# A change to a kernel

A Trainium2 kernel in raw Bass. Each change is traced through the code before it is run; then its result is given, and at the end why.

## The inputs

From the reference program:

~~~python
kernel_name = 'mk_adaln_d2_jaxref_r8_5ba522'
~~~

The reference program's inputs, by name, type and shape:

~~~text
L0_attn_x: float32 [2, 1024, 128]
L0_attn_w_qkv: float32 [384, 128]
L0_attn_b_qkv: float32 [384]
L0_attn_w_lepe: float32 [128, 1, 3]
L0_attn_b_lepe: float32 [128]
L0_ffn_wqkv: float32 [2, 128, 1536]
L0_ffn_q_scale: float32 [2, 64]
L0_ffn_k_scale: float32 [2, 64]
L0_ffn_wo: float32 [2, 512, 128]
L0_ffn_ln_g: float32 [2, 128]
L0_ffn_ln_b: float32 [2, 128]
L0_ffn_w1: float32 [2, 128, 682]
L0_ffn_b1: float32 [2, 682]
L0_ffn_w2: float32 [2, 341, 128]
L0_ffn_b2: float32 [2, 128]
L0_c: float32 [2, 128]
L0_wmod: float32 [128, 768]
L1_attn_Wq: float32 [128, 128]
L1_attn_bq: float32 [128]
L1_attn_Wk: float32 [128, 128]
L1_attn_bk: float32 [128]
L1_attn_Wv: float32 [128, 128]
L1_attn_bv: float32 [128]
L1_attn_gamma: float32 [128]
L1_attn_beta: float32 [128]
L1_ffn_Wg: float32 [4, 128, 4]
L1_ffn_bg: float32 [4, 4]
L1_ffn_W1: float32 [4, 128, 512]
L1_ffn_b1: float32 [4, 512]
L1_ffn_W2: float32 [4, 512, 128]
L1_ffn_b2: float32 [4, 128]
L1_c: float32 [2, 128]
L1_wmod: float32 [128, 768]
~~~

## The kernel

This version passes the check below. Parts that the changes do not touch are left out, as marked.

~~~python
from contextlib import ExitStack, contextmanager
import numpy as np
import concourse.bass as bass
import concourse.mybir as mybir
F32 = mybir.dt.float32
BF16 = mybir.dt.bfloat16
F32R = mybir.dt.float32r
I32 = mybir.dt.int32
RSQRT_BITS = float(0x5F3759DF)
ALU = mybir.AluOpType
ACT = mybir.ActivationFunctionType
AX = mybir.AxisListType
P = 128
BATCH, SEQ, DIM = 2, 1024, 128
TOK = BATCH * SEQ
CHUNK = 512
CHUNKS = TOK // CHUNK
TILES = TOK // P
SEQ_TILES = SEQ // P
EPS = 1e-5
HEADS, HEAD_DIM = 16, 8
GROUP = 4
GROUPS = HEADS // GROUP
UNITS = GROUPS * BATCH
# ... lines 25 to 27 left out
RING = 3
DEPTH, W_HEADS, W_DIM, WINDOW, HID = 2, 8, 64, 64, 341
INNER = W_HEADS * W_DIM
# ... lines 31 to 34 left out
MASKED = -1e37
# ... lines 36 to 40 left out
def low_part(dve, dst, src, high):
    return dve.tensor_tensor(dst, src, high.bitcast(F32), ALU.subtract)
def matmul_split(pe, out, w_high, w_low, x_high, x_low, start=True, stop=True):
    pe.matmul(out, w_high, x_high, start=start, stop=False)
    pe.matmul(out, w_high, x_low, start=False, stop=False)
    return pe.matmul(out, w_low, x_high, start=False, stop=stop)
# ... lines 47 to 54 left out
    half = np.arange(0, HEAD_DIM, 2, dtype=f)
# ... lines 56 to 61 left out
    half = np.arange(0, W_DIM, 2, dtype=f)
# ... lines 63 to 77 left out
    band = np.where((j >= q) & (j <= q + WINDOW), 0.0, MASKED).astype(f)
    first = np.where((np.arange(P)[:, None] < WINDOW) & (j < WINDOW), f(MASKED), band).astype(f)
    c["band"] = np.stack([np.tile(band, (1, 2)), np.tile(first, (1, 2))], 1)
# ... lines 81 to 84 left out
def sems(nc, *names):
    return [nc.alloc_semaphore(n) for n in names]
@contextmanager
def scope(nc):
    before = nc.snapshot_sems()
    yield
    nc.clear_and_free_semaphores(nc.allocated_since(before))
    nc.all_engine_barrier()
# ... lines 93 to 98 left out
    c_in, w_in, ident_in, loaded, silu, mods, exps, chain = sems(
        nc, "c_loaded", "wmod_loaded", "identity_loaded", "residents_loaded", "silu_ready", "mod_ready", "exp_ready",
        "mod_chain")
    ctx = ExitStack()
# ... lines 103 to 108 left out
        block = ctx.enter_context(nc.Block())
        @block.sync
        def _(sp):
            sp.dma_start(k.c[:, :], A["c"]).then_inc(c_in, 16)
            for l in range(2):
                sp.dma_start(w[:, l, :], A[f"wmod{l}"]).then_inc(w_in, 16)
            sp.dma_start(k.ident[:, :], A["identity"]).then_inc(ident_in, 16)
            sp.dma_start(k.ones_mean[:, :], A["ones_mean"]).then_inc(loaded, 16)
            sp.wait_ge(loaded, 32)
        @block.scalar
        def _(act):
            act.dma_start(k.x[:, :], A["x"]).then_inc(loaded, 16)
            act.wait_ge(c_in, 16)
            act.activation(e[:, :], k.c[:, :], ACT.Exp, scale=-1.0).then_inc(exps, 1)
        @block.tensor
        def _(pe):
            pe.wait_ge(w_in, 32)
            pe.wait_ge(silu, 1)
            for l in range(2):
                for m in range(PARTS):
                    last = pe.matmul(ps[:, l, m, :], w[:, l, m * DIM:(m + 1) * DIM],
                                     s[:, l * BATCH:(l + 1) * BATCH], start=True, stop=True)
            last.then_inc(mods, 1)
# ... lines 132 to 153 left out
LN_SEMS = ("mean", "centred", "squared", "var", "rooted", "inverse", "spread", "scaled", "shifted")
def layer_norm(nc, k, tag, src, dst, scale, shift, residual=None, names=sems, aside=None):
    mean, centred, squared, var, rooted, inverse, spread, scaled, shifted = names(nc, *(f"{tag}_{n}" for n in LN_SEMS))
    ctx = ExitStack()
# ... lines 158 to 162 left out
        at = [slice(c * CHUNK, (c + 1) * CHUNK) for c in range(CHUNKS)]
# ... lines 164 to 166 left out
        block = ctx.enter_context(nc.Block())
# ... lines 168 to 173 left out
            def variance(c):
                pe.wait_ge(squared, c + 1)
                if c >= 2:
                    pe.wait_ge(rooted, c - 1)
                for t in range(4):
                    i = 4 * c + t
                    last = pe.matmul(var_bank[c][:, t:t + 1], sq[:, i * P:(i + 1) * P], k.ones_mean[:, 0:1],
                                     start=True, stop=True)
                last.then_inc(var, 1)
            def spread_inverse(c):
                pe.wait_ge(inverse, c + 1)
                for t in range(4):
                    i = 4 * c + t
                    last = pe.matmul(spread_bank[c][:, t * P:(t + 1) * P], inv[:, i:i + 1].broadcast_to([P, P]),
                                     k.ident[:, :], start=True, stop=True)
                last.then_inc(spread, 1)
# ... lines 190 to 196 left out
            def square(c):
                act.wait_ge(centred, c + 1)
                act.activation(sq[:, at[c]], d[:, at[c]], ACT.Square).then_inc(squared, 1)
            def root(c):
                act.wait_ge(var, c + 1)
                act.activation(dev[:, tiles[c]], var_bank[c], ACT.Sqrt, bias=k.eps[:, 0:1]).then_inc(rooted, 1)
            def add_shift(c):
                act.wait_ge(scaled, c + 1)
                act.activation(dst[:, at[c]], d[:, at[c]], ACT.Identity, bias=shift(c * CHUNK // SEQ))\
                   .then_inc(shifted, 1)
# ... lines 207 to 216 left out
            def centre(c):
                dve.wait_ge(mean, c + 1)
                dve.tensor_tensor(d[:, at[c]], src[:, at[c]], k.psum[:, c, :], ALU.subtract).then_inc(centred, 1)
            def invert(c):
                dve.wait_ge(rooted, c + 1)
                dve.reciprocal(inv[:, tiles[c]], dev[:, tiles[c]]).then_inc(inverse, 1)
            def rescale(c):
                dve.wait_ge(spread, c + 1)
                dve.scalar_tensor_tensor(d[:, at[c]], d[:, at[c]], scale(c * CHUNK // SEQ), spread_bank[c],
                                         ALU.mult, ALU.mult).then_inc(scaled, 1)
# ... lines 227 to 242 left out
    def __init__(self, nc, k, tag, src, dst, room, banks, scale, shift):
        self.k, self.src, self.dst, self.scale, self.shift = k, src, dst, scale, shift
        self.d, self.sq, self.dev, self.inv = room
        self.at = [slice(c * CHUNK, (c + 1) * CHUNK) for c in range(CHUNKS)]
        self.tiles = [slice(4 * c, 4 * c + 4) for c in range(CHUNKS)]
        self.bank = [k.psum[:, b, :] for b in banks]
        (self.mean, self.centred, self.squared, self.var, self.rooted, self.inverse, self.spread, self.scaled,
         self.shifted) = sems(nc, *(f"{tag}_{n}" for n in LN_SEMS))
    def average(self, pe, c):
        pe.matmul(self.bank[c], self.k.ones_mean[:, :], self.src[:, self.at[c]], start=True, stop=True)\
          .then_inc(self.mean, 1)
    def centre(self, dve, c):
        dve.wait_ge(self.mean, c + 1)
        dve.tensor_tensor(self.d[:, self.at[c]], self.src[:, self.at[c]], self.bank[c], ALU.subtract)\
           .then_inc(self.centred, 1)
    def square(self, act, c):
        act.wait_ge(self.centred, c + 1)
        act.activation(self.sq[:, self.at[c]], self.d[:, self.at[c]], ACT.Square).then_inc(self.squared, 1)
    def variance(self, pe, c):
        pe.wait_ge(self.squared, c + 1)
        for t in range(4):
            i = 4 * c + t
            last = pe.matmul(self.bank[c][:, t:t + 1], self.sq[:, i * P:(i + 1) * P], self.k.ones_mean[:, 0:1],
                             start=True, stop=True)
        last.then_inc(self.var, 1)
    def root(self, act, c):
        act.wait_ge(self.var, c + 1)
        act.activation(self.dev[:, self.tiles[c]], self.bank[c][:, 0:4], ACT.Sqrt, bias=self.k.eps[:, 0:1])\
           .then_inc(self.rooted, 1)
    def invert(self, dve, c):
        dve.wait_ge(self.rooted, c + 1)
        dve.reciprocal(self.inv[:, self.tiles[c]], self.dev[:, self.tiles[c]]).then_inc(self.inverse, 1)
    def spread_inverse(self, pe, c):
        pe.wait_ge(self.inverse, c + 1)
        for t in range(4):
            i = 4 * c + t
            last = pe.matmul(self.bank[c][:, t * P:(t + 1) * P], self.inv[:, i:i + 1].broadcast_to([P, P]),
                             self.k.ident[:, :], start=True, stop=True)
        last.then_inc(self.spread, 1)
    def rescale(self, dve, c):
        dve.wait_ge(self.spread, c + 1)
        dve.scalar_tensor_tensor(self.d[:, self.at[c]], self.d[:, self.at[c]], self.scale(c * CHUNK // SEQ),
                                 self.bank[c], ALU.mult, ALU.mult).then_inc(self.scaled, 1)
    def add_shift(self, act, c):
        act.wait_ge(self.scaled, c + 1)
        act.activation(self.dst[:, self.at[c]], self.d[:, self.at[c]], ACT.Identity,
                       bias=self.shift(c * CHUNK // SEQ)).then_inc(self.shifted, 1)
# ... lines 290 to 297 left out
class OperandRing:
    BLOCKS = (((0, 1, 4), (2, 3), (5,)), ((0, 2, 5), (1, 3), (4,)))
    def __init__(self, nc, k, tag, ctx):
        def tiles(name):
            return [ctx.enter_context(nc.sbuf_tensor(f"{tag}_{name}{r}", [P, 2, SEQ], BF16)) for r in range(RING)]
        self.parts = k.parts
        self.part = [ctx.enter_context(nc.sbuf_tensor(f"{tag}_{n}", [P, 2, TOK], BF16)) for n in ("hi", "mid", "lo")]
# ... lines 305 to 307 left out
        self.loaded = sems(nc, *(f"{tag}_operands_loaded{r}" for r in range(RING)))
        self.cleared, self.ones_set = sems(nc, f"{tag}_operands_cleared", f"{tag}_ones_set")
# ... lines 310 to 318 left out
        b, first, last = ((0, 0, 1), (0, 1, GROUPS), (1, 0, GROUPS))[portion]
        at = slice(first * GROUP * HEAD_DIM, last * GROUP * HEAD_DIM)
# ... lines 321 to 324 left out
    def load(self, sp, unit):
        r, b, g = unit % RING, unit // GROUPS, unit % GROUPS
        for which, dst in ((0, self.q[r]), (1, self.k[r])):
            for p in range(2):
                at = TILE_ROWS * p
                sp.dma_start(dst[at:at + TERMS * HEAD_DIM, :, :],
                             self.parts[which, b, g, p].rearrange("d c j t -> (d c) (j t)")).then_inc(self.loaded[r], 16)
class Projection:
    STEPS = 2 * CHUNKS
    def __init__(self, nc, k, tag, norm_of, h, A, rotary, operands, ctx, slots):
        def sb(name, shape, dt=F32):
            return ctx.enter_context(nc.sbuf_tensor(f"{tag}_{name}", shape, dt))
# ... lines 337 to 345 left out
        self.k, self.h, self.rotary, self.operands, self.part = k, h, rotary, operands, operands.part
# ... lines 347 to 360 left out
        room = (slots[:, CHUNKS:2 * CHUNKS, :].rearrange("p s n -> p (s n)"),
                slots[:, 3 * CHUNKS:4 * CHUNKS, :].rearrange("p s n -> p (s n)"),
                sb("deviation", [P, TILES]), sb("inverse", [P, TILES]))
        src, scale, shift = norm_of
        self.norm = ChunkNorm(nc, k, f"{tag}_ln", src, h, room, [3, 4, 5, 6], scale, shift)
# ... lines 366 to 373 left out
    def load(self, sp):
        for dst, src in self.loads:
            sp.dma_start(dst, src).then_inc(self.w_in, 16)
    def load_tables(self, act):
        for dst, src in self.tables:
# ... lines 379 to 479 left out
    def take_values(self, act):
# ... lines 481 to 485 left out
        for c in range(CHUNKS):
            b, t0 = c // 2, c % 2 * 4
# ... lines 488 to 517 left out
    def clean_values(self, dve, c):
        if not self.rotary:
            same, raw, clean = self.same[:, c, :], self.vraw[:, c, :], self.k.v_ch[:, self.cols[c]]
# ... lines 521 to 542 left out
def attention(nc, k, tag, scale, causal, operands, front, pool_aside=None, behind=None, early=None):
# ... lines 544 to 552 left out
    STEPS = 2 * SEQ_TILES
# ... lines 554 to 557 left out
    ctx = ExitStack()
    with ctx:
        def sb(name, shape, dt=F32):
            return (early or ctx).enter_context(nc.sbuf_tensor(f"{tag}_{name}", shape, dt))
        q_op, k_op, loaded = operands.q, operands.k, operands.loaded
# ... lines 563 to 610 left out
        block = ctx.enter_context(nc.Block())
        @block.sync
        def _(sp):
            def rows(n):
                it, half = n // 2, n % 2
# ... lines 616 to 660 left out
        def _(pe):
# ... lines 662 to 688 left out
            def turn(n):
                buf = last_turn if behind and n + 1 == UNITS else claim(("turn", n))
                pe.wait_ge(evacuated, 2 * n + 2)
                for t in range(SEQ_TILES):
                    last = pe.transpose(buf[:, t * P:(t + 1) * P], sums[:, t // 4, t % 4 * P:(t % 4 + 1) * P],
                                        k.ident[:, :])
                last.then_inc(ring_ready, 1)
            def score(g, i):
                it, half, t = g // STEPS, g // SEQ_TILES % 2, g % SEQ_TILES
# ... lines 698 to 704 left out
            def values(g):
                it, half, t = g // STEPS, g // SEQ_TILES % 2, g % SEQ_TILES
# ... lines 707 to 754 left out
            for g in range(LAST):
                it, half = g // STEPS, g // SEQ_TILES % 2
# ... lines 757 to 775 left out
        def _(act):
# ... lines 777 to 803 left out
        def _(dve):
# ... lines 805 to 809 left out
            def rows(n):
                e, it, half = number["rows", n], n // 2, n % 2
# ... lines 812 to 819 left out
            def turn(n):
# ... lines 821 to 854 left out
        def _(pool):
# ... lines 856 to 874 left out
            def stage(it):
                r = it % RING
                src = k.v_tok[:, :, it, :].rearrange("p t (h c) -> p t h c", c=HEAD_DIM)
# ... lines 878 to 908 left out
                        if behind and t == 3:
                            then.split_weights(pool, it)
# ... lines 911 to 920 stand in the diff
    def convolve(self, pool):
        tap, acc, term, v = self.tap, self.acc, self.term, self.v
        pool.dma_start(tap[:, :], self.source).then_inc(self.loaded, 16)
        pool.wait_ge(self.loaded, 16)
        pool.tensor_scalar(acc[:, :, :], v, tap[:, 1:2], tap[:, 3:4], ALU.mult, ALU.add).then_inc(self.taps_done, 1)
        n = 1
        for weight, dst, src in ((0, slice(1, SEQ), slice(0, SEQ - 1)), (2, slice(0, SEQ - 1), slice(1, SEQ))):
            pool.wait_ge(self.taps_done, n)
            pool.tensor_scalar(term[:, :, dst], v[:, :, src], tap[:, weight:weight + 1], None, ALU.mult)\
                .then_inc(self.taps_done, 1)
# ... lines 931 to 964 stand in the diff
        s = Core()
        s.y = sb("y", [P, TOK])
        s.h_high, s.h_low = sb("h_high", [P, TOK], F32R), sb("h_low", [P, TOK], F32R)
        s.w_high, s.w_low = sb("wqkv_high", [P, 3, INNER], F32R), sb("wqkv_low", [P, 3, INNER], F32R)
# ... lines 969 to 973 left out
        s.scales = sb("scales", [P, 4, W_DIM])
        s.raw = sb("wqkv", [P, 3, INNER])
        s.table = sb("table", [P, 4, SEQ_TILES, W_DIM])
# ... lines 977 to 1009 stand in the diff
                  "win_scored", "win_max", "win_exp", "win_summed", "win_sum_inverse", "win_normed",
# ... lines 1011 to 1017 stand in the diff
           h_split, a_ready, g_ready, gelu_done, gated, out_ready, ffn_added, *v_shifted),
          ExitStack() as ctx):
        def sb(name, shape, dt=F32):
            return ctx.enter_context(nc.sbuf_tensor(f"wl{l}_{name}", shape, dt))
        qk = sb("qk", [P, Q_RING, 2, INNER])
        part = sb("part", [P, 2, INNER])
        sq = sb("sq", [P, 2, INNER])
# ... lines 1025 to 1032 stand in the diff
        total = sb("total", [P, UNITS_W, QUAD])
        o_ch = sb("o_ch", [P, 2, PAIRS, P])
        gelu, hid = sb("gelu_x", [P, 2, NT, CHUNK]), sb("hidden", [P, 2, NT, CHUNK])
        deviation, inverse = sb("deviation", [P, TILES]), sb("inverse", [P, TILES])
        room = qk[:, :, :, :].rearrange("p r w c -> p (r w c)")
# ... lines 1038 to 1043 stand in the diff
        p_bank = k.psum[:, 2, :].rearrange("p (j e n) -> p j e n", j=2, e=2)
        o_bank = k.psum[:, 3, :].rearrange("p (j n) -> p j n", j=PAIRS)
        q_bank, k_bank, qv_bank, ko_bank = (k.psum[:, i, :] for i in (4, 5, 6, 7))
        half = DIM // 2
        block = ctx.enter_context(nc.Block())
# ... lines 1049 to 1052 left out
        def pairs(ap):
            return ap.rearrange("p (j n) -> p j n", j=PAIRS)
        def shifts(i):
# ... lines 1056 to 1061 stand in the diff
                if i >= V_RING:
                    sp.wait_ge(valued, 2 * (i - V_RING) + 2)
                sp.dma_start(vs[W_DIM:P, i % V_RING, :], v[0:W_DIM, i % V_RING, :])\
                  .then_inc(v_shifted[i % V_RING], 16)
                if i + 1 < TILES:
                    if i + 1 >= V_RING:
                        sp.wait_ge(valued, 2 * (i + 1 - V_RING) + 2)
                    sp.dma_start(vs[0:W_DIM, (i + 1) % V_RING, :], v[W_DIM:P, i % V_RING, :])\
                      .then_inc(v_shifted[(i + 1) % V_RING], 16)
            for i in range(TILES - V_RING, TILES):
                sp.wait_ge(v_shifted[i % V_RING], shifts(i))
            if upcoming:
                upcoming.load(sp)
        @block.tensor
        def _(pe):
            def project(i, which, bank):
                a = tok(i)
                pe.matmul(bank, s.h_high[:, a], s.w_high[:, which, :], start=True, stop=False)
# ... lines 1080 to 1086 stand in the diff
            def project_k(i):
                if i:
                    pe.wait_ge(k_rotated, 3 * i)
                project(i, 1, k_bank).then_inc(k_ready, 1)
            def project_v(i):
                if i:
                    pe.wait_ge(q_taken, i)
                project(i, 2, qv_bank).then_inc(v_ready, 1)
            def turn_q(i):
                pe.wait_ge(q_scaled, i + 1)
# ... lines 1097 to 1101 left out
            def turn_k(i):
                pe.wait_ge(k_scaled, i + 1)
# ... lines 1104 to 1111 left out
            def score(u):
                i, g = u // 2, u % 2
                if g == 0:
                    pe.wait_ge(q_taken, i + 1)
# ... lines 1116 to 1121 stand in the diff
                    pe.matmul(k.psum[:, e, 0:2 * KEYS], k.ident_bf[:, :], s.band[:, int(i % SEQ_TILES == 0), :],
                              start=True, stop=False, skip_group_check=True)
                for j in range(2):
                    for e, w in ((0, 0), (1, 1), (0, 1), (1, 0)):
                        rows, at = slice(e * W_DIM, (e + 1) * W_DIM), slice(w * WINDOW, (w + 1) * WINDOW)
# ... lines 1127 to 1162 left out
            def average(c):
                pe.wait_ge(h_cleared, BATCH)
                pe.wait_ge(h_shifted, 2 * (c + 1))
                if c >= 2:
                    pe.wait_ge(n5.scaled, c - 1)
                n5.average(pe, c)
# ... lines 1169 to 1183 left out
            def ffn_down(c):
# ... lines 1185 to 1187 left out
                else:
                    pe.wait_ge(ffn_added, c - 1)
                for i, m in enumerate(HID_TILES):
# ... lines 1191 to 1197 stand in the diff
                    turn_q(n - LAG_T)
                    turn_k(n - LAG_T)
                if n < TILES:
                    project_q(n)
                if LAG_S <= n < TILES + LAG_S:
                    score(2 * (n - LAG_S) + 1)
                if LAG_O <= n < TILES + LAG_O:
# ... lines 1205 to 1210 stand in the diff
                    values(2 * (n - LAG_O))
                if LAG_T <= n < TILES + LAG_T:
                    score(2 * (n - LAG_T))
                if LAG_V <= n < TILES + LAG_V:
                    project_v(n - LAG_V)
# ... lines 1216 to 1245 left out
                    up_values(c + 1)
                ffn_down(c)
        @block.scalar
# ... lines 1249 to 1254 stand in the diff
                act.activation(s.h_high[half:P, lo:hi], s.y[half:P, lo - 1:hi - 1], ACT.Copy)\
                   .then_inc(h_high_done, 1)
            def square(i, which, bank, ready, reduced, done):
                act.wait_ge(ready, i + 1)
                if i:
                    act.wait_ge(reduced, i)
                act.activation(sq[:, which, :], bank, ACT.Square).then_inc(done, 1)
            def root(c):
                act.wait_ge(q_reduced, 4 * c + 4)
                act.wait_ge(k_reduced, 4 * c + 4)
                at = stat[:, 4 * c:4 * c + 4, :, :]
                act.activation(at, at, ACT.Sqrt).then_inc(rooted, 1)
# ... lines 1267 to 1278 left out
            def take_v(i):
                act.wait_ge(v_ready, i + 1)
                if i >= V_RING:
                    act.wait_ge(valued, 2 * (i - V_RING) + 2)
                    for done in (i - V_RING, i - V_RING + 1):
                        act.wait_ge(v_shifted[done % V_RING], shifts(done))
                act.activation(v[:, i % V_RING, :], qv_bank, ACT.Copy).then_inc(v_taken, 1)
# ... lines 1286 to 1297 left out
                act.activation(pt[:, u % 2, :, :, :], p_bank, ACT.Copy).then_inc(p_taken, 1)
            def take_o(i):
                act.wait_ge(valued, 2 * i + 2)
# ... lines 1301 to 1312 stand in the diff
                if n < TILES:
                    square(n, 0, q_bank, q_ready, q_reduced, q_squared)
                if LAG_S <= n < TILES + LAG_S:
# ... lines 1316 to 1350 left out
        def _(dve):
            def split_h(c):
# ... lines 1353 to 1355 left out
                b0 = int(c % 2 == 0)
                lo, hi = c * CHUNK + b0, (c + 1) * CHUNK
# ... lines 1358 to 1360 left out
            def rotate(i, which, bank, squared, added, turned, done):
                t, src = i % SEQ_TILES, heads(bank)
# ... lines 1363 to 1378 left out
            def invert(c):
                dve.wait_ge(rooted, c + 1)
                at = stat[:, 4 * c:4 * c + 4, :, :]
                dve.tensor_scalar(at, at, 1e-12, None, ALU.max).then_inc(floored, 1)
                dve.wait_ge(floored, c + 1)
                dve.reciprocal(at, at).then_inc(inverted, 1)
# ... lines 1385 to 1398 left out
            def split_ffn(c):
                dve.wait_ge(n5.shifted, c + 1)
                if c == 0:
                    dve.wait_ge(v_ready, TILES)
                high_part(dve, s.h_high[:, cols[c]], h[:, cols[c]]).then_inc(h_high2_done, 1)
                dve.wait_ge(h_high2_done, c + 1)
                low_part(dve, s.h_low[:, cols[c]], h[:, cols[c]], s.h_high[:, cols[c]]).then_inc(h_split, 1)
            def gate_hidden(c):
                for i, m in enumerate(HID_TILES):
# ... lines 1408 to 1411 left out
                    dve.scalar_tensor_tensor(hid[0:m, c % 2, i, :], k.psum[0:m, a_banks[i], :],
                                             s.cols[0:m, B1_A + i:B1_A + i + 1], gelu[0:m, c % 2, i, :],
                                             ALU.add, ALU.mult).then_inc(gated, 1)
            def add_ffn(c):
                dve.wait_ge(out_ready, c + 1)
                dve.scalar_tensor_tensor(s.y[:, cols[c]], k.psum[:, 4 + c % 2, :], s.cols[:, B2:B2 + 1],
                                         s.y[:, cols[c]], ALU.add, ALU.add).then_inc(ffn_added, 1)
            def add_layers(c):
# ... lines 1420 to 1434 stand in the diff
                    invert(n // 4 - 1)
                if n < TILES:
                    rotate(n, 0, q_bank, q_squared, q_added, q_turned, q_rotated)
# ... lines 1438 to 1444 left out
                if LAG_Y <= n:
                    add_y(n - LAG_Y)
                if LAG_S <= n < TILES + LAG_S:
# ... lines 1448 to 1453 stand in the diff
                    n5.centre(dve, 1)
                    n5.rescale(dve, 0)
            n5.invert(dve, 1)
            n5.centre(dve, 2)
# ... lines 1458 to 1478 left out
        def _(pool):
            def add(i, which, rotated, done):
                pool.wait_ge(rotated, 3 * i + 3)
                at = qk[:, i % Q_RING, which, :]
                pool.tensor_tensor(at, at, part[:, which, :], ALU.add).then_inc(done, 1)
            def scale(i, which, added, done):
                pool.wait_ge(inverted, i // 4 + 1)
                pool.wait_ge(added, i + 1)
                at = heads(qk[:, i % Q_RING, which, :])
                pool.tensor_tensor(at, at, stat[:, i, which, :].unsqueeze(2).broadcast_to([P, W_HEADS, W_DIM]),
                                   ALU.mult).then_inc(done, 1)
# ... lines 1490 to 1494 left out
            def split_w1():
                pool.wait_ge(s.weights_loaded, 16 * LAYER_WEIGHTS * (l + 1))
                pool.tensor_copy(s.w1_high[:, :], s.w1[:, :]).then_inc(w1_high_done, 1)
                pool.wait_ge(w1_high_done, 1)
                low_part(pool, s.w1_low[:, :], s.w1[:, :], s.w1_high[:, :]).then_inc(w1_split, 1)
            def shift_tokens(c):
                pool.wait_ge(y_added, 4 * c + 4)
                pool.tensor_copy(h[0:half, cols[c]], s.y[0:half, cols[c]]).then_inc(h_shifted, 1)
                lo, hi = c * CHUNK + int(c % 2 == 0), (c + 1) * CHUNK
# ... lines 1504 to 1510 stand in the diff
                if n < TILES:
                    add(n, 0, q_rotated, q_added)
                if LAG_S <= n:
# ... lines 1514 to 1520 left out
                if n == TILES + LAG_S - 2:
# ... lines 1522 to 1524 left out
                    for b in range(BATCH):
                        pool.memset(h[half:P, b * SEQ:b * SEQ + 1], 0.0).then_inc(h_cleared, 1)
# ... lines 1527 to 1531 left out
            if upcoming:
                pool.wait_ge(v_ready, TILES)
                pool.wait_ge(k_rotated, 3 * TILES)
                upcoming.prepare(pool)
# ... lines 1536 to 1543 stand in the diff
        sp.dma_start(s.scales[:, :, :], A["win_scales"][l]).then_inc(self.scales_in, 16)
    def load_rest(self, sp):
        s, A, l = self.s, self.A, self.l
        sp.dma_start(s.cols[:, :], A["win_cols"][l]).then_inc(self.cols_in, 16)
        for dst, src in ((s.wo[:, :, :], A["win_wo"][l]), (s.w1[:, :], A["win_w1"][l]),
                         (s.w2[:, :, :], A["win_w2"][l])):
            sp.dma_start(dst, src).then_inc(s.weights_loaded, 16)
        sp.wait_ge(self.cols_in, 16)
    def prepare(self, pool):
        s = self.s
# ... lines 1554 to 1564 stand in the diff
        room = heads_and_experts_room(nc, a)
        k.v_tok = early.enter_context(nc.sbuf_tensor("v_tok1", [P, SEQ_TILES, UNITS, 32], F32))
        k.att = early.enter_context(nc.sbuf_tensor("att1", [P, SEQ_TILES, UNITS, 32], F32))
# ... lines 1568 to 1572 left out
def heads_and_experts_room(nc, ctx):
    def sb(name, shape, dt=F32):
        return ctx.enter_context(nc.sbuf_tensor(f"moe_{name}", shape, dt))
    room = Core()
    room.norm = sb("norm_cols", [P, 2])
    room.centred_x, room.square = sb("centred_x", [P, TOK]), sb("square", [P, TOK])
    room.deviation, room.inverse = sb("deviation", [P, TILES]), sb("inverse", [P, TILES])
    room.var3, room.guess, room.scratch = (sb(n, [P, TILES]) for n in ("var3", "guess", "scratch"))
    room.b1 = sb("b1", [P, EXPERTS, FF_TILES])
    room.b2 = sb("b2", [P, EXPERTS])
    room.wg = sb("wg", [P, ROUNDS, EXPERTS])
    room.bg = sb("bg", [P, ROUNDS, EXPERTS])
    room.w2_low = sb("w2_low", [P, EXPERTS, FF_TILES, DIM], F32R)
    room.logit = sb("logit", [P, TILES, EXPERTS])
    room.top = sb("top", [P, TILES])
    room.ex = sb("exp", [P, TILES, EXPERTS])
    room.rank = sb("rank", [P, TILES, EXPERTS])
    room.wins = sb("wins", [P, TILES, EXPERTS])
    room.weight = sb("weight", [P, TILES, EXPERTS])
    room.rows = sb("weight_rows", [TILES // 2 * EXPERTS, 2, P])
    room.total = sb("total", [P, TILES])
    return room
def heads_and_experts(nc, k, A, part, h, store, ctx, own, room):
    def sb(name, shape, dt=F32):
        return ctx.enter_context(nc.sbuf_tensor(f"moe_{name}", shape, dt))
    def over(name, size):
        sb(f"over_{name}", [P, size // 4])
    cur, norm, centred_x, square = k.v_ch, room.norm, room.centred_x, room.square
    deviation, inverse = room.deviation, room.inverse
# ... lines 1602 to 1628 left out
    raw = cur[:, :].rearrange("p (t c) -> p t c", c=DIM)
    same = centred_x[:, :].rearrange("p (t c) -> p t c", c=DIM)
    z = square[:, :].rearrange("p (t c) -> p t c", c=DIM)
    room = (centred_x, square, deviation, inverse)
# ... lines 1633 to 1636 left out
    STEPS = ROUNDS * PER_ROUND
# ... lines 1638 to 1643 left out
    weights_loaded, norm_loaded, small_loaded = sems(nc, "moe_w_loaded", "moe_norm_loaded", "moe_small_loaded")
# ... lines 1645 to 1740 left out
    def on_pe(pe):
# ... lines 1742 to 1776 left out
        def gate_logits(g):
            r, half = g // 2, g % 2
# ... lines 1779 to 1834 left out
    def on_act(act):
# ... lines 1836 to 1840 left out
        def activate(n, gate=None):
# ... lines 1842 to 1890 left out
    def on_pool(pool):
# ... lines 1892 to 1979 left out
    def on_dve(dve):
# ... lines 1981 to 2112 left out
    then = Core()
    then.load_weights, then.load_z, then.on_sp = load_weights, load_z, on_sp
    then.tail_on_pe, then.last_variance, then.on_pe = tail_on_pe, last_variance, on_pe
    then.tail_on_act, then.last_root, then.on_act = tail_on_act, last_root, on_act
    then.tail_on_dve, then.on_dve = tail_on_dve, on_dve
    then.split_weights, then.on_pool = split_weights, on_pool
    return then
def build(nc, A, out):
    k = Core()
    k.A = A
    with ExitStack() as ctx:
        def sb(name, shape, dt=F32):
            return ctx.enter_context(nc.sbuf_tensor(name, shape, dt))
        k.x = sb("x_ch", [P, TOK])
        k.ident = sb("ident", [P, P])
# ... lines 2128 to 2131 left out
        k.mod = sb("mod", [P, 2, 6, BATCH])
        k.psum = ctx.enter_context(nc.psum_tensor("psum", [P, 8, 512], F32))
        k.parts = nc.dram_tensor("qk_parts", (2, BATCH, GROUPS, 2, HEAD_DIM, TERMS, 2, SEQ), BF16).ap()
        k.z = nc.dram_tensor("z_heads", (BATCH, HEADS, SEQ, HEAD_DIM), F32).ap()
        k.gate_rows = nc.dram_tensor("gate_rows", (2 * ROUNDS, EXPERTS, TOK // 2), F32).ap()
        prologue(nc, k, A)
# ... lines 2138 to 2148 stand in the diff
                norm_of = (k.x, part(0, 1), part(0, 0))
# ... lines 2150 to 2158 stand in the diff
    i = {n: np.asarray(a) for n, a in inputs.items()}
    f = np.ascontiguousarray
    A = dict(shape_constants())
    A["x"] = f(i["L0_attn_x"].reshape(TOK, DIM).T)
# ... lines 2163 to 2181 left out
    scales = np.stack([i["L0_ffn_q_scale"], i["L0_ffn_q_scale"][:, rot],
# ... lines 2183 to 2200 left out
    A = {n[3:]: nc.dram_tensor(n, a.shape, mybir.dt.from_np(a.dtype), kind="ExternalInput").ap()
         for n, a in arrays.items()}
# ... lines 2203 to 2206 left out
~~~

## The check

Each version is built for the chip and then run in the instruction-level simulator with its race detector on. The run must end, and the outputs must be finite and agree with the reference within bounds. A version can fail by a data race, a semaphore race, a deadlock, NaN or inf, wrong values, a read of memory that it has not written, or a refusal by the build. The simulator fills memory that was never written with NaN and refuses most reads of bytes that still belong to an earlier tile. The race detector takes semaphore waits and drains, with what follows from them, as order. Queue order serves between TensorE's matmuls and transposes, except in the row-tile case below; on another engine it does not order a compute instruction's write after an earlier compute instruction's read, whatever the distance. It also counts as data races, when nothing orders them, two engines on one PSUM bank and 32-partition quadrant, reads included; two matmuls from different row tiles of one tiling mode into one bank and quadrant; and two Pool instructions in which different Q7 cores both read or both write the same 16 partitions, the cores being counted from each operand's start partition. A wait on an engine's compute instruction covers its earlier compute instructions. Most reads of SBUF or PSUM bytes last written under another tensor's name are refused, padding included.

## Change 1, to the kernel above

~~~diff
--- before.py
+++ after.py
@@ -911,10 +911,10 @@
             if behind:
                 then.on_pool(pool)
 class Lepe:
-    def __init__(self, nc, k, A, ctx):
+    def __init__(self, nc, k, A, ctx, acc):
         self.loaded, self.taps_done = sems(nc, "taps_loaded", "taps_done")
         self.tap = ctx.enter_context(nc.sbuf_tensor("lepe_taps", [P, 4], F32))
-        self.acc = ctx.enter_context(nc.sbuf_tensor("lepe", [P, BATCH, SEQ], F32))
+        self.acc = acc
         self.term = ctx.enter_context(nc.sbuf_tensor("lepe_term", [P, BATCH, SEQ], F32))
         self.v = k.v_ch[:, :].rearrange("p (b n) -> p b n", b=BATCH)
         self.source = A["lepe"]
@@ -931,34 +931,93 @@
             pool.wait_ge(self.taps_done, n + 1)
             pool.tensor_tensor(acc[:, :, dst], acc[:, :, dst], term[:, :, dst], ALU.add).then_inc(self.taps_done, 1)
             n += 2
-def residual_attention(nc, k, tag, lepe):
-    turned, drained = sems(nc, f"{tag}_att_turned", f"{tag}_turned_drained")
-    gate = lambda b: k.mod[:, 0, 2, b:b + 1]
-    acc, x = lepe.acc, k.x[:, :].rearrange("p (b n) -> p b n", b=BATCH)
-    with nc.Block() as block:
-        @block.tensor
-        def _(pe):
-            for c in range(CHUNKS):
-                b, t0 = c // 2, c % 2 * 4
-                for t in range(4):
-                    last = pe.transpose(k.psum[:, c, t * P:(t + 1) * P],
-                                        k.att[:, t0 + t, b * GROUPS:(b + 1) * GROUPS, :].rearrange("p g c -> p (g c)"),
-                                        k.ident[:, :])
-                last.then_inc(turned, 1)
-        @block.vector
-        def _(dve):
-            def add_gated(c):
-                b, at = c // 2, slice(c % 2 * CHUNK, (c % 2 + 1) * CHUNK)
-                dve.wait_ge(drained, c + 1)
-                dve.scalar_tensor_tensor(x[:, b, at], acc[:, b, at], gate(b), x[:, b, at], ALU.mult, ALU.add)
-            for c in range(CHUNKS):
-                b, at = c // 2, slice(c % 2 * CHUNK, (c % 2 + 1) * CHUNK)
-                dve.wait_ge(turned, c + 1)
-                dve.tensor_tensor(acc[:, b, at], acc[:, b, at], k.psum[:, c, :], ALU.add).then_inc(drained, 1)
-                if c:
-                    add_gated(c - 1)
-            add_gated(CHUNKS - 1)
-def windowed_layers(nc, k, A, part):
+class Opening:
+    def __init__(self, nc, k, s, A, acc, room, prologue, part):
+        self.k, self.s, self.acc, self.prologue = k, s, acc, prologue
+        self.turned, self.drained, self.added = sems(nc, "open_turned", "open_drained", "open_added")
+        self.norm = ChunkNorm(nc, k, "ln1", k.x, s.y, room, [0, 1, 2, 3], part(0, 4), part(0, 3))
+        self.x = k.x[:, :].rearrange("p (b n) -> p b n", b=BATCH)
+        self.band_in, self.xpos_in = s.band_in, s.xpos_in
+        self.constants = [(s.xpos[:, :, :, :], A["xpos"], s.xpos_in), (s.band32[:, :, :], A["band"], s.band_in)]
+    def load(self, sp):
+        self.prologue.load(sp)
+        for dst, src, done in self.constants:
+            sp.dma_start(dst, src).then_inc(done, 16)
+    def turn(self, pe, c):
+        k, b, t0 = self.k, c // 2, c % 2 * 4
+        for t in range(4):
+            last = pe.transpose(k.psum[:, c, t * P:(t + 1) * P],
+                                k.att[:, t0 + t, b * GROUPS:(b + 1) * GROUPS, :].rearrange("p g c -> p (g c)"),
+                                k.ident[:, :])
+        last.then_inc(self.turned, 1)
+    def average(self, pe, c):
+        pe.wait_ge(self.added, c + 1)
+        self.norm.average(pe, c)
+    def on_pe(self, pe):
+        for c in range(CHUNKS):
+            self.turn(pe, c)
+        self.average(pe, 0)
+        self.average(pe, 1)
+        self.norm.variance(pe, 0)
+        self.norm.variance(pe, 1)
+        self.norm.spread_inverse(pe, 0)
+        self.norm.spread_inverse(pe, 1)
+        self.average(pe, 2)
+        self.average(pe, 3)
+        pe.wait_ge(self.prologue.split, 1)
+    def slot_on_pe(self, pe, n):
+        for c in (2, 3):
+            if n == 1:
+                self.norm.variance(pe, c)
+            if n == 2:
+                self.norm.spread_inverse(pe, c)
+    def on_act(self, act):
+        self.norm.square(act, 0)
+        self.norm.square(act, 1)
+        self.norm.root(act, 0)
+        self.norm.root(act, 1)
+        self.norm.add_shift(act, 0)
+    def slot_on_act(self, act, n):
+        if n == 0:
+            self.norm.add_shift(act, 1)
+        for c in (2, 3):
+            if n == 1:
+                self.norm.square(act, c)
+            if n == 2:
+                self.norm.root(act, c)
+            if n == 4:
+                self.norm.add_shift(act, c)
+    def add(self, dve, c):
+        b, at = c // 2, slice(c % 2 * CHUNK, (c % 2 + 1) * CHUNK)
+        acc, x = self.acc[:, b, at], self.x[:, b, at]
+        dve.wait_ge(self.turned, c + 1)
+        dve.tensor_tensor(acc, acc, self.k.psum[:, c, :], ALU.add).then_inc(self.drained, 1)
+        dve.wait_ge(self.drained, c + 1)
+        dve.scalar_tensor_tensor(x, acc, self.k.mod[:, 0, 2, b:b + 1], x, ALU.mult, ALU.add).then_inc(self.added, 1)
+    def on_dve(self, dve):
+        self.add(dve, 0)
+        self.add(dve, 1)
+        self.norm.centre(dve, 0)
+        self.norm.centre(dve, 1)
+        self.add(dve, 2)
+        self.norm.invert(dve, 0)
+        self.norm.invert(dve, 1)
+        self.norm.rescale(dve, 0)
+        self.norm.rescale(dve, 1)
+        self.add(dve, 3)
+    def slot_on_dve(self, dve, n):
+        for c in (2, 3):
+            if n == 0:
+                self.norm.centre(dve, c)
+            if n == 2:
+                self.norm.invert(dve, c)
+            if n == 3:
+                self.norm.rescale(dve, c)
+    def on_pool(self, pool):
+        self.prologue.prepare(pool)
+        pool.wait_ge(self.band_in, 16)
+        pool.tensor_copy(self.s.band[:, :, :], self.s.band32[:, :, :]).then_inc(self.s.banded, 1)
+def windowed_layers(nc, k, A, part, acc):
     with ExitStack() as ctx:
         def sb(name, shape, dt=F32):
             return ctx.enter_context(nc.sbuf_tensor(f"win_{name}", shape, dt))
@@ -977,33 +1036,25 @@
         s.xpos = sb("xpos", [P, 4, SEQ_TILES, W_DIM])
         s.band32 = sb("band32", [P, 2, 2 * KEYS])
         s.band = sb("band", [P, 2, 2 * KEYS], BF16)
-        once = [(s.band32[:, :, :], A["band"]), (s.xpos[:, :, :, :], A["xpos"])]
-        loaded, s.weights_loaded = sems(nc, "win_constants_loaded", "layer_weights_loaded")
+        s.xpos_in, s.band_in, s.banded, s.weights_loaded = sems(
+            nc, "win_xpos_loaded", "win_band_loaded", "win_band_ready", "layer_weights_loaded")
+        s.v = k.att[:, :, :, :].rearrange("p t u c -> p (t u c)").rearrange("p (r c) -> p r c", c=INNER)
+        s.v_shift = acc[:, :, :].rearrange("p b n -> p (b n)").rearrange("p (r c) -> p r c", c=INNER)
         prologues = [LayerPrologue(nc, s, A, l) for l in range(DEPTH)]
-        with nc.Block() as block:
-            @block.sync
-            def _(sp):
-                for dst, src in once:
-                    sp.dma_start(dst, src).then_inc(loaded, 16)
-                prologues[0].load(sp)
-        def constants_and_weights(pool):
-            pool.wait_ge(loaded, 16 * len(once))
-            pool.tensor_copy(s.band[:, :, :], s.band32[:, :, :])
-            prologues[0].prepare(pool)
-        layer_norm(nc, k, "ln1", k.x, s.y, part(0, 4), part(0, 3), aside=constants_and_weights)
         for l in range(DEPTH):
-            window_layer(nc, k, s, prologues, l, part(0, 5))
+            window_layer(nc, k, s, prologues, l, part(0, 5), A, acc if l == 0 else None, part)
 LN_G, LN_B, B2, B1_A, B1_G, COLS = 0, 1, 2, 3, 6, 9
 LAYER_WEIGHTS = 3
-def window_layer(nc, k, s, prologues, l, gate):
+def window_layer(nc, k, s, prologues, l, gate, A, acc, modulation):
     LAG_V, LAG_T, LAG_S, LAG_O, LAG_Y = 4, 5, 6, 7, 8
     SLOTS = TILES + LAG_Y
     UNITS_W = 2 * TILES
     Q_RING, V_RING, K_RING = 6, 4, 3
     NT = len(HID_TILES)
+    split_at = {1: 1, 5: 2, 6: 3} if acc is not None else {1: 1, 2: 2, 3: 3}
     upcoming = prologues[l + 1] if l + 1 < DEPTH else None
     with (rearmed(nc, *(f"{n}_{l}" for n in (
-                  "win_h_high", "win_h_low", "win_cleared", "win_q_ready", "win_k_ready", "win_v_ready", "win_q_squared",
+                  "win_h_high", "win_h_low", "win_h_low_rest", "win_cleared", "win_q_ready", "win_k_ready", "win_v_ready", "win_q_squared",
                   "win_k_squared", "win_q_rotated", "win_k_rotated", "win_q_reduced", "win_k_reduced",
                   "win_rooted", "win_floored", "win_inverted", "win_q_added", "win_k_added", "win_q_scaled",
                   "win_k_scaled", "win_q_turned", "win_k_turned", "win_q_taken", "win_k_passed", "win_v_taken",
@@ -1011,7 +1062,7 @@
                   "win_p_turned", "win_p_taken", "win_valued", "win_o_taken", "win_projected", "win_y_added", "ffn_w1_high",
                   "ffn_w1_split", "ffn_h_cleared", "ffn_h_shifted", "ffn_h_high", "ffn_h_split", "ffn_a", "ffn_g",
                   "ffn_gelu", "ffn_gated", "ffn_out", "ffn_y_added")), *(f"win_v_shifted{r}_{l}" for r in range(V_RING))) as
-          (h_high_done, h_low_done, cleared, q_ready, k_ready, v_ready, q_squared, k_squared, q_rotated, k_rotated,
+          (h_high_done, h_low_done, h_low_rest, cleared, q_ready, k_ready, v_ready, q_squared, k_squared, q_rotated, k_rotated,
            q_reduced, k_reduced, rooted, floored, inverted, q_added, k_added, q_scaled, k_scaled, q_turned,
            k_turned, q_taken, k_passed, v_taken, scored, max_done, exp_done, summed, sum_inverse, normed, p_turned,
            p_taken, valued, o_taken, projected, y_added, w1_high_done, w1_split, h_cleared, h_shifted, h_high2_done,
@@ -1025,8 +1076,7 @@
         stat = sb("stat", [P, TILES, 2, W_HEADS])
         q_ch = sb("q_ch", [P, 2, PAIRS, P])
         k_ch = sb("k_ch", [P, K_RING, PAIRS, WINDOW + P])
-        v = sb("v", [P, V_RING, INNER])
-        vs = sb("v_shift", [P, V_RING, INNER])
+        v, vs = s.v, s.v_shift
         mx = sb("mx", [P, UNITS_W, QUAD])
         pr = sb("pr", [P, 3, 2, 2, KEYS])
         pt = sb("pt", [P, 2, 2, 2, P])
@@ -1038,6 +1088,10 @@
         h, centred_x, square_x = (room[:, i * TOK:(i + 1) * TOK] for i in range(3))
         n5 = ChunkNorm(nc, k, f"ln5{l}", h, h, (centred_x, square_x, deviation, inverse), [4, 5, 4, 5],
                        lambda b: s.cols[:, LN_G:LN_G + 1], lambda b: s.cols[:, LN_B:LN_B + 1])
+        if acc is not None:
+            opening = Opening(nc, k, s, A, acc, (gelu[:, :, :, :].rearrange("p a b n -> p (a b n)")[:, 0:TOK],
+                                                 hid[:, :, :, :].rearrange("p a b n -> p (a b n)")[:, 0:TOK],
+                                                 deviation, inverse), prologues[0], modulation)
         a_banks = (3, 6, 7)
         cols = [slice(c * CHUNK, (c + 1) * CHUNK) for c in range(CHUNKS)]
         s_banks = k.psum[:, 0:2, 0:2 * KEYS].rearrange("p e (j n) -> p e j n", j=2)
@@ -1056,6 +1110,8 @@
             return 16 * (2 * (i // V_RING + 1) - int(i % V_RING == 0))
         @block.sync
         def _(sp):
+            if acc is not None:
+                opening.load(sp)
             prologues[l].load_rest(sp)
             for i in range(TILES):
                 sp.wait_ge(v_taken, i + 1)
@@ -1080,7 +1136,10 @@
                 pe.matmul(bank, s.h_high[:, a], s.w_low[:, which, :], start=False, stop=False)
                 return pe.matmul(bank, s.h_low[:, a], s.w_high[:, which, :], start=False, stop=True)
             def project_q(i):
-                pe.wait_ge(h_low_done, 2 * (i // 4 + 1))
+                if i < 4:
+                    pe.wait_ge(h_low_done, 2)
+                else:
+                    pe.wait_ge(h_low_rest, 2 * (i // 4))
                 if i:
                     pe.wait_ge(q_rotated, 3 * i)
                 project(i, 0, q_bank).then_inc(q_ready, 1)
@@ -1116,6 +1175,8 @@
                     pe.wait_ge(k_passed, i + 1)
                     if i:
                         pe.wait_ge(k_passed, i)
+                    else:
+                        pe.wait_ge(s.banded, 1)
                 if u:
                     pe.wait_ge(exp_done, QUAD * u)
                 for e in range(2):
@@ -1191,7 +1252,8 @@
                     last = pe.matmul(k.psum[:, 4 + c % 2, :], s.w2[0:m, i, :], hid[0:m, c % 2, i, :],
                                      start=i == 0, stop=i == NT - 1)
                 last.then_inc(out_ready, 1)
-            pe.wait_ge(s.weights_loaded, 16 * LAYER_WEIGHTS * (l + 1))
+            if acc is not None:
+                opening.on_pe(pe)
             pe.wait_ge(cleared, 1)
             for n in range(SLOTS):
                 if LAG_T <= n < TILES + LAG_T:
@@ -1205,6 +1267,10 @@
                     turn_p(2 * (n - LAG_O) + 1)
                 if n < TILES:
                     project_k(n)
+                if n == LAG_Y:
+                    pe.wait_ge(s.weights_loaded, 16 * LAYER_WEIGHTS * (l + 1))
+                if acc is not None:
+                    opening.slot_on_pe(pe, n)
                 if LAG_Y <= n:
                     project_o(n - LAG_Y)
                 if LAG_O <= n < TILES + LAG_O:
@@ -1249,6 +1315,8 @@
         def _(act):
             def split_h(c):
                 at = slice(c * CHUNK, (c + 1) * CHUNK)
+                if acc is not None:
+                    act.wait_ge(opening.norm.shifted, c + 1)
                 act.activation(s.h_high[0:half, at], s.y[0:half, at], ACT.Copy).then_inc(h_high_done, 1)
                 b0 = int(c % 2 == 0)
                 lo, hi = c * CHUNK + b0, (c + 1) * CHUNK
@@ -1301,12 +1369,16 @@
                 if i >= 2:
                     act.wait_ge(projected, i - 1)
                 act.activation(o_ch[:, i % 2, :, :], o_bank, ACT.Copy).then_inc(o_taken, 1)
+            if acc is not None:
+                opening.on_act(act)
             split_h(0)
             for n in range(SLOTS):
+                if acc is not None:
+                    opening.slot_on_act(act, n)
                 if n % 4 == 0 and 4 <= n < TILES + 4:
                     root(n // 4 - 1)
-                if 1 <= n < CHUNKS:
-                    split_h(n)
+                if n in split_at:
+                    split_h(split_at[n])
                 if LAG_T <= n < TILES + LAG_T:
                     take_q(n - LAG_T)
                     take_k(n - LAG_T)
@@ -1420,15 +1492,16 @@
                 dve.wait_ge(ffn_added, c + 1)
                 dve.scalar_tensor_tensor(k.x[:, cols[c]], s.y[:, cols[c]], gate(c * CHUNK // SEQ), k.x[:, cols[c]],
                                          ALU.mult, ALU.add)
+            if acc is not None:
+                opening.on_dve(dve)
             for b in range(BATCH):
                 for t in (s.h_high, s.h_low):
                     dve.memset(t[half:P, b * SEQ:b * SEQ + 1].bitcast(F32), 0.0)
             split_h(0)
             dve.memset(k_ch[:, 0, :, 0:WINDOW], 0.0)
             dve.memset(vs[0:W_DIM, 0, :], 0.0).then_inc(cleared, 1)
+            dve.wait_ge(prologues[l].tabled, 4)
             for n in range(SLOTS):
-                if 1 <= n < CHUNKS:
-                    split_h(n)
                 if LAG_S <= n < TILES + LAG_S:
                     row_max(2 * (n - LAG_S) + 1)
                 if n % 4 == 0 and 4 <= n < TILES + 4:
@@ -1448,6 +1521,8 @@
                     row_sum(2 * (n - LAG_S) + 1)
                 if n < TILES:
                     reduce(n, 1, k_squared, k_reduced)
+                if acc is not None:
+                    opening.slot_on_dve(dve, n)
                 if n == SLOTS - 2:
                     n5.centre(dve, 0)
                     n5.invert(dve, 0)
@@ -1504,7 +1579,27 @@
                 pool.wait_ge(h_shifted, 2 * c + 1)
                 pool.tensor_copy(h[half:P, lo:hi], s.y[half:P, lo - 1:hi - 1]).then_inc(h_shifted, 1)
                 pool.wait_ge(h_shifted, 2 * c + 2)
+            def split_h(c):
+                at = slice(c * CHUNK, (c + 1) * CHUNK)
+                pool.wait_ge(q_added, n)
+                pool.wait_ge(k_added, n)
+                if n > LAG_V:
+                    pool.wait_ge(q_scaled, n - LAG_V)
+                    pool.wait_ge(k_scaled, n - LAG_V)
+                pool.wait_ge(h_high_done, 2 * c + 1)
+                low_part(pool, s.h_low[0:half, at], s.y[0:half, at], s.h_high[0:half, at]).then_inc(h_low_rest, 1)
+                b0 = int(c % 2 == 0)
+                lo, hi = c * CHUNK + b0, (c + 1) * CHUNK
+                pool.wait_ge(h_low_rest, 2 * c - 1)
+                pool.wait_ge(h_high_done, 2 * c + 2)
+                low_part(pool, s.h_low[half:P, lo:hi], s.y[half:P, lo - 1:hi - 1], s.h_high[half:P, lo:hi])\
+                    .then_inc(h_low_rest, 1)
+                pool.wait_ge(h_low_rest, 2 * c)
+            if acc is not None:
+                opening.on_pool(pool)
             for n in range(TILES + LAG_S):
+                if n in split_at:
+                    split_h(split_at[n])
                 if LAG_V <= n < TILES + LAG_V:
                     scale(n - LAG_V, 0, q_added, q_scaled)
                     scale(n - LAG_V, 1, k_added, k_scaled)
@@ -1536,8 +1631,9 @@
 class LayerPrologue:
     def __init__(self, nc, s, A, l):
         self.s, self.A, self.l = s, A, l
-        self.wqkv_in, self.scales_in, self.cols_in, self.high = sems(
-            nc, *(f"next_{n}_{l}" for n in ("wqkv_loaded", "scales_loaded", "cols_loaded", "w_high")))
+        self.wqkv_in, self.scales_in, self.cols_in, self.high, self.split, self.tabled = sems(
+            nc, *(f"next_{n}_{l}" for n in ("wqkv_loaded", "scales_loaded", "cols_loaded", "w_high", "w_split",
+                                            "tables_ready")))
     def load(self, sp):
         s, A, l = self.s, self.A, self.l
         sp.dma_start(s.raw[:, :, :], A["win_wqkv"][l]).then_inc(self.wqkv_in, 16)
@@ -1554,11 +1650,13 @@
         pool.wait_ge(self.wqkv_in, 16)
         pool.tensor_copy(s.w_high[:, :, :], s.raw[:, :, :]).then_inc(self.high, 1)
         pool.wait_ge(self.high, 1)
-        low_part(pool, s.w_low[:, :, :], s.raw[:, :, :], s.w_high[:, :, :])
+        low_part(pool, s.w_low[:, :, :], s.raw[:, :, :], s.w_high[:, :, :]).then_inc(self.split, 1)
         pool.wait_ge(self.scales_in, 16)
+        pool.wait_ge(s.xpos_in, 16)
         for a in range(4):
             pool.tensor_tensor(s.table[:, a, :, :], s.xpos[:, a, :, :],
-                               s.scales[:, a, :].unsqueeze(1).broadcast_to([P, SEQ_TILES, W_DIM]), ALU.mult)
+                               s.scales[:, a, :].unsqueeze(1).broadcast_to([P, SEQ_TILES, W_DIM]), ALU.mult)\
+                .then_inc(self.tabled, 1)
 def causal_block(nc, k, A, part, h, out):
     with ExitStack() as a, ExitStack() as early:
         k.v_ch = a.enter_context(nc.sbuf_tensor("v_ch1", [P, TOK], F32))
@@ -2138,11 +2236,13 @@
         m = k.mod
         def part(l, i):
             return lambda b: m[:, l, i, b:b + 1]
+        held = ExitStack()
+        k.att = held.enter_context(nc.sbuf_tensor("att0", [P, SEQ_TILES, UNITS, 32], F32))
+        acc = held.enter_context(nc.sbuf_tensor("lepe", [P, BATCH, SEQ], F32))
         with scope(nc), ExitStack() as a:
             k.v_ch = a.enter_context(nc.sbuf_tensor("v_ch0", [P, TOK], F32))
             k.v_tok = a.enter_context(nc.sbuf_tensor("v_tok0", [P, SEQ_TILES, UNITS, 32], F32))
-            k.att = a.enter_context(nc.sbuf_tensor("att0", [P, SEQ_TILES, UNITS, 32], F32))
-            lepe = Lepe(nc, k, A, a)
+            lepe = Lepe(nc, k, A, a, acc)
             with ExitStack() as ring:
                 operands = OperandRing(nc, k, "att0", ring)
                 h = ring.enter_context(nc.sbuf_tensor("h0", [P, TOK], F32))
@@ -2150,9 +2250,8 @@
                 attention(nc, k, "att0", 1.0 / float(np.sqrt(HEAD_DIM)), False, operands,
                           lambda ctx, slots: Projection(nc, k, "rot", norm_of, h, A, True, operands, ctx, slots),
                           lepe.convolve)
-            residual_attention(nc, k, "res0", lepe)
-        with scope(nc):
-            windowed_layers(nc, k, A, part)
+        with held, scope(nc):
+            windowed_layers(nc, k, A, part, acc)
         with scope(nc), nc.sbuf_tensor("h1", [P, TOK], F32) as h:
             causal_block(nc, k, A, part, h, out)
 def lay_out(inputs):
~~~

### Trace

1. The diff in its order.
- `Lepe` takes `acc` from outside.
- `residual_attention` goes. `Opening` replaces it: transposes, gated add and norm ln1 (`ChunkNorm`, banks 0 to 3), spread over layer 0's engines.
- `windowed_layers`: `s.v` views `k.att`, `s.v_shift` views `acc`; semaphores `xpos_in`, `band_in`, `banded`; the first load block and ln1's `layer_norm` go.
- `window_layer`: `split_at`; `h_low_rest`; `v`, `vs` taken from `s`; ln1's room in `gelu`/`hid`/`deviation`/`inverse`.
- Queues: SP gets `opening.load`; PE gets opening slots, the `banded` wait and a later `weights_loaded` wait; ACT gets a `shifted` wait and new split slots; DVE keeps `split_h(0)` and waits `tabled`; Pool takes `split_h(1..3)`.
- `LayerPrologue` adds `split`, `tabled` and an `xpos_in` wait. `build` holds `att0` and `lepe` through the windowed layers.

2. Shapes and names. `att0` holds 8*8*32 = 2048 floats, `lepe` 2*1024 = 2048. Both become 4 rows of `INNER` = 512, which is `V_RING` = 4. `HID_TILES` is left out; 341 in tiles of 128 gives NT = 3, so `gelu` and `hid` hold 3072 floats and `[:, 0:TOK]` fits. The `rearmed` names and the tuple each gain one entry at position 3. Window `part` is an SBUF tensor there, but the modulation function arrives as `modulation`. Closed.

3. Space. Two 8 KiB tensors, `att0` and `lepe`, live on, while `v` and `vs` of 8 KiB each vanish. The windowed peak does not grow. `held` is entered first and left last, before `causal_block`.

4. Gated add. For c=0, PE `turn` writes bank 0, `turned`=1. DVE adds into `acc` (`drained`=1), waits for it, then writes `x` (`added`=1). PE `average(0)` waits `added` 1 before it overwrites bank 0 and reads `x`. c=3 uses 4 throughout. The bank is never shared by two unordered engines, and the read after write on DVE has its own wait. Closed.

5. Norm chain in a bank. `centre` waits `mean`; `square` waits `centred`; `variance` waits `squared`, so the DVE read is over. `spread_inverse` waits `inverse`, which follows `rooted`, so ACT's read of the bank is over; `rescale` waits `spread`. Every step is issued in order 0,1,2,3, so the counts c+1 are right. `d` in place is ordered through the whole chain, and `add_shift` waits `scaled`.

6. Does the start deadlock? DVE: add 0, add 1, centre 0, centre 1, add 2, invert 0/1, rescale 0/1, add 3. PE: four turns, averages 0/1, variances, spreads, then `average(2)` needing `added` 3 and `average(3)` needing 4. `rescale(1)` needs `spread` 2, issued before `average(2)`; then add 3 runs. ACT gives squares 0/1 and roots 0/1. PE next waits `split` 1, which needs only SP's load and Pool; then `cleared`, which needs DVE `split_h(0)`, then `h_high_done` from ACT after `scaled` 1. No cycle.

7. Slots for chunks 2 and 3. DVE slot 0 centres (`mean` 3, 4 are issued before PE's loop). ACT slot 1 squares; PE slot 1 takes variances after `project_k(1)`. ACT slot 2 roots at its top, before its squares of tile 2. PE slot 2 issues both projections before `spread_inverse`, so DVE can finish its reduce and `invert` at the end of slot 2. DVE slot 3 rescales, ACT slot 4 adds the shift. Each waits only on something that can be reached. Closed.

8. Do banks 0 to 3 meet window traffic too soon? `score(0)` at slot 5 writes banks 0/1; it waits `q_taken` 1, behind `q_scaled` and DVE rotations that come after `rescale(0)` and `(1)`. `turn_p` starts at slot 6 and `values` at slot 7, in banks 2 and 3; DVE's `rescale(2)`, `(3)` in slot 3 lie before the rotations of tile 4, which `project_q(5)` waits for (`q_rotated` 15). Closed.

9. Is `att` overwritten while still read? ACT `take_v(0)` writes row 0 after `v_ready` 1, a PE increment later than all transposes, so they are covered. SP's shifts follow `v_taken`. For `acc`, DVE's memset of `vs[0:64, 0]` covers chunk 0, which DVE itself read in the gated add. Queue order does not serve for write after read, but `centre(0)` waits `mean` 1, incremented by PE after `added` 1. Rows 1 to 3 are written by DMA, behind PE's wait on `added` 4. Closed. The names stay `att0` and `lepe`, so no foreign bytes are read.

10. Splits on Pool. c=1: ACT at slot 1 waits `shifted` 2, then raises `h_high_done` to 3 and 4. Pool waits 3, writes the lower half (`h_low_rest`=1), waits 1 and 4, writes the upper half (2), waits 2. PE `project_q(4)` waits 2*(4//4) = 2; i=8 waits 4; i=12 waits 6. In layer 0, c=2 and c=3 are split in slots 5 and 6, ahead of slots 8 and 12; ACT's `shifted` 3, 4 come from slot 4. Layer 1 has slots 1,2,3.

11. Pool cores. The upper-half instruction starts at partition 64, so core 0 works there while full-width instructions give 64..79 to core 4. Before it stand waits `q_added` n and `k_added` n, and at n=5 `q_scaled` 1 and at n=6 `q_scaled` 2, exactly what slots 4 and 5 produced through `scale(n - LAG_V)`. Those cover `prepare` and the band copy as well. The final wait on `2 * c` protects the following instructions. The Trainium skill's GPSIMD page says consecutive Pool instructions are no barrier between cores; these waits supply it. The call adding K lies in left-out lines, but `scale` consumes `k_added` i+1, and that count is consistent. Operands are SBUF only, as GpSimd requires.

12. DVE no longer splits chunks 1 to 3; does `add_y` overwrite `s.y` too early? Column 511 is written by `add_y(3)` at slot 11, read by Pool for c=1; PE waited `h_low_rest` 2 at slot 4 and `add_y` depends on PE. Column 1535 is written at slot 19, after PE's wait of 6 at slot 12. Column 1023 is not read for c=2, since lo-1 = 1024. ACT's reads are covered by Pool's `h_high_done` waits. The DVE memset columns 0 and 1024 are outside Pool's ranges. Closed.

13. Tables and weights. DVE waits `tabled` 4 before any rotation; PE waits `split` 1 before any projection; `banded` is waited for before the first band matmul. Layer 1's load overwrites `s.raw` and `s.scales` after SP waits on `v_shifted`, derived from `v_ready`, behind both PE's `split` wait and DVE's `tabled` wait. `weights_loaded` is now waited for at n=8, immediately ahead of `project_o(0)`, the first `wo` reader. Closed.

14. Reuse of `gelu`: ACT rewrites what its own `add_shift` read, but it waited `shifted` 4 at slot 6. `hid` and `inverse` are rewritten by DVE long after PE's reads, which later PE increments cover; `deviation` follows DVE's increments.

15. Weighing: no fault was found. The riskiest new access is the DVE memset of `vs` over `acc`, closed by `dve.wait_ge(self.mean, c + 1)` after PE's `pe.wait_ge(self.added, c + 1)`; next is Pool's upper-half split, closed by its added/scaled waits. The remaining risk sits in left-out lines. The forecast is that it passes.

Verdict before the run: it passes the check (chance of passing: 84 in 100).

### Result

The version passed the check. It also gave the right result on a Trainium2 chip.

## Why change 1 passed

A near version failed with a data race:

~~~text
RaceCondition: Serialization hazard (Pool instruction with Q7 core 4 reading SBUF partitions 64-79 then Pool instruction with Q7 core 0 reading SBUF partitions 64-79): the earlier instruction is Pool instruction #52 and engine Pool is only synchronized with Pool instructions through #49 when the current instruction issues; two Q7 cores both reading, or both writing, the same 16 SBUF partitions at the same time can corrupt data and hang the Pool engine (seen on trn2 hardware). Make the Pool engine wait for the earlier instruction's completion before it issues the current one.
Earlier instruction:
[cut]
~~~

From that version to this one:

~~~diff
--- before.py
+++ after.py
@@ -1582,11 +1582,18 @@
             def split_h(c):
                 at = slice(c * CHUNK, (c + 1) * CHUNK)
+                pool.wait_ge(q_added, n)
+                pool.wait_ge(k_added, n)
+                if n > LAG_V:
+                    pool.wait_ge(q_scaled, n - LAG_V)
+                    pool.wait_ge(k_scaled, n - LAG_V)
                 pool.wait_ge(h_high_done, 2 * c + 1)
                 low_part(pool, s.h_low[0:half, at], s.y[0:half, at], s.h_high[0:half, at]).then_inc(h_low_rest, 1)
                 b0 = int(c % 2 == 0)
                 lo, hi = c * CHUNK + b0, (c + 1) * CHUNK
+                pool.wait_ge(h_low_rest, 2 * c - 1)
                 pool.wait_ge(h_high_done, 2 * c + 2)
                 low_part(pool, s.h_low[half:P, lo:hi], s.y[half:P, lo - 1:hi - 1], s.h_high[half:P, lo:hi])\
                     .then_inc(h_low_rest, 1)
+                pool.wait_ge(h_low_rest, 2 * c)
             if acc is not None:
                 opening.on_pool(pool)
~~~

The easiest place to break was Pool's new `split_h`. Its second `low_part` starts at partition 64, so Q7 core 0 works on partitions 64-79. The full-width Pool `tensor_tensor` calls in `add` and `scale` start at 0 and give those partitions to core 4.

The check's rule, which the GPSIMD page supports by saying that consecutive Pool instructions are no barrier between cores, wants the earlier one complete first. `pool.wait_ge(q_added, n)` and `pool.wait_ge(k_added, n)` supply that. For n above 4 the waits on `q_scaled` and `k_scaled` at `n - LAG_V` do too: 1 at n=5 and 2 at n=6 in layer 0. `pool.wait_ge(h_low_rest, 2 * c)` guards whatever full-width work follows.

The near version lacked these waits and had only the `h_high_done` waits, which ACT raises. Its message names core 4 then core 0, both reading 64-79, with Pool instruction #52 earlier and Pool synchronized only through #49. That fits a full-width instruction before the upper-half split. Likely #52 is slot 0's K `add`, ahead of `split_h(1)` in slot 1; the message does not name the pair in code. There `k_added` 1 is the missing wait.

The trace in hindsight. The forecast was right. Step 11 decided it: it set core 0 against core 4 on partitions 64 to 79 and matched the added and scaled waits to what earlier slots produce, which is the pair the near version's message reports. Step 2 rested on the left-out `HID_TILES`, and step 11 on the left-out call that adds K. Step 8 placed the start of `turn_p` with part of PE's loop unprinted. The pass settles those doubts for the simulator, and the chip run gave the right result. Step 15 ranked the `vs` memset above the Pool split, though the near version shows the Pool split to be where a missing wait fails.

To carry over. When work that starts at partition 64 is moved onto Pool between full-width Pool instructions, check that Pool waits for the completion of the preceding full-width one before it, and for its own completion before the next full-width one.
